# A change to a kernel

A Trainium2 kernel in raw Bass. Each change is traced through the code before it is run; then its result is given, and at the end why.

## The inputs

From the reference program:

~~~python
kernel_name = 'mk_cond_seq_d2_seqx_r8_93f5f1'
~~~

The reference program's inputs, by name, type and shape:

~~~text
x: float32 [32, 128, 128]
cond_2048: float32 [32, 256]
mask_BxS_ik0: int32 [32, 128]
mask_BxSx1_fk1: float32 [32, 128, 1]
L0_cond_norm_scale: float32 [128]
L0_cond_norm_bias: float32 [128]
L0_cond_Wq: float32 [128, 128]
L0_cond_bq: float32 [128]
L0_cond_Wk: float32 [128, 128]
L0_cond_bk: float32 [128]
L0_cond_Wv: float32 [128, 128]
L0_cond_bv: float32 [128]
L0_cond_film_emb_W: float32 [256, 256]
L0_cond_film_emb_b: float32 [256]
L0_cond_film_norm_scale: float32 [128]
L0_cond_film_norm_bias: float32 [128]
L0_cond_film_out_W: float32 [128, 128]
L0_cond_film_out_b: float32 [128]
L1_cond_ln_w: float32 [128]
L1_cond_ln_b: float32 [128]
L1_cond_Wq: float32 [128, 128]
L1_cond_bq: float32 [128]
L1_cond_Wk: float32 [128, 128]
L1_cond_bk: float32 [128]
L1_cond_Wv: float32 [128, 128]
L1_cond_bv: float32 [128]
L1_cond_W_emb: float32 [256, 256]
L1_cond_b_emb: float32 [256]
L1_cond_ln2_w: float32 [128]
L1_cond_ln2_b: float32 [128]
L1_cond_W_out: float32 [128, 128]
L1_cond_b_out: float32 [128]
~~~

## The kernel

This version passes the check below. Parts that the changes do not touch are left out, as marked.

~~~python
from contextlib import ExitStack
import concourse.bass as bass
from concourse import mybir
F32 = mybir.dt.float32
F16 = mybir.dt.float16
BF16 = mybir.dt.bfloat16
I32 = mybir.dt.int32
ALU = mybir.AluOpType
ACT = mybir.ActivationFunctionType
AX = mybir.AxisListType
NSEQ, T, D, E = 32, 128, 128, 256
HEADS = (16, 8)
G = 4
SPL = NSEQ // G
NSTEP = 2 * SPL
EPS = 1e-5
Q, K, V, O = range(4)
NV = 10
V_G1, V_B1, V_BS, V_BT, V_G2, V_B2 = range(4, NV)
def cond_attention(nc, x, cond, mask0, mask1, vectors, weights, emb_w, out):
    ctx = ExitStack()
    with ctx:
        def sb(name, shape, dt=F32):
            return ctx.enter_context(nc.sbuf_tensor(name, shape, dt))
        def two(name, shape, dt=F32):
            return [sb(f"{name}{p}", shape, dt) for p in (0, 1)]
        def sem(name):
            return ctx.enter_context(nc.semaphore(name))
        ident = sb("ident", [128, 128])
        ident16 = sb("ident16", [128, 128], F16)
# ... lines 31 to 36 left out
        w_raw = sb("w_raw", [128, 2, 4, 128])
# ... lines 38 to 52 left out
        bq_col = sb("bq_col", [128, 2])
# ... lines 54 to 70 left out
        film_a = sb("film_a", [128, 2 * NSEQ])
        film_b = sb("film_b", [128, 2 * NSEQ])
        xs = sb("xs", [128, NSTEP * G, 128])
# ... lines 74 to 79 left out
        xh_t = two("xh_t", [128, 512], F16)
        xl_t = two("xl_t", [128, 512], F16)
        q_nmax = two("q_nmax", [128, G * 16], F16)
        q_nmax_t = two("q_nmax_t", [64, 128], F16)
        eq_t = two("eq_t", [128, 512])
        k_nmax = two("k_nmax", [128, G])
        ek_t = two("ek_t", [128, 512])
        k_sum = two("k_sum", [128, G])
        k_rsum = two("k_rsum", [128, G])
        ekn_t = two("ekn_t", [128, 512])
        ek = two("ek", [128, 512])
# ... lines 91 to 98 left out
        yn = two("yn", [128, G, 128])
        u_t = two("u_t", [128, 512])
        tanh_t = two("tanh_t", [128, 512])
        h_t = two("h_t", [128, 512])
        bank = [ctx.enter_context(nc.psum_tensor(f"bank{b}", [128, 512], F32)) for b in range(8)]
        b_xt, b_q, b_k, b_v, b_kv, b_y0, b_y1, b_out = bank
        b_y = (b_y0, b_y1)
        x_copied = [sem(f"x_copied{i}") for i in (0, 1)]
        x_in = [sem(f"x_in{i}") for i in range(4)]
# ... lines 108 to 114 left out
        R = {n: sem("r_" + n) for n in setup.split()}
        RL = {n: [sem(f"r_{n}{l}") for l in (0, 1)]
              for n in "w_gain w_hi w_lo shift bias_ps bias_hi biases".split()}
        names = ("xsums xstat xadj xrstd xnorm xt xh xl qm qmax qmaxt qmaxT qc eq k kmax kexp krsum ekn ekt ek "
                 "v vs kv at y qrsum ynorm ysums ystat yadj yrstd z zt u th h out res dout")
        S = {n: sem("s_" + n) for n in names.split()}
        AHEAD = {n: 1 for n in "ekt ek kv at y qrsum ynorm ysums ystat yadj".split()}
        AHEAD.update({n: 2 for n in "yrstd z zt u th h out res".split()})
        def wait(eng, name, value):
            if isinstance(value, int) and value <= 0:
                return
            eng.wait_ge(S[name], value + AHEAD.get(name, 0))
        def wait_apart(eng, *pairs):
            on_register = [(name, eng.lower_val(value + AHEAD.get(name, 0))) for name, value in pairs
                           if not isinstance(value, int)]
            for name, value in pairs:
                if isinstance(value, int):
                    wait(eng, name, value)
            if on_register:
                eng.wait_ge(R["ones"], 1)
            for name, value in on_register:
                eng.wait_ge(S[name], value)
        def bodies(eng, body, extra):
            def single(t, extra=None):
                body(t, t // 2, t % 2, *[(s // SPL if 0 <= s < NSTEP else None) for s in (t + 1, t, t - 1, t - 2)],
                     extra=extra or (lambda point: None))
            single(0, extra)
            single(1)
            with eng.Fori(0, SPL // 2 - 1) as pair:
                for j in (0, 1):
                    body(pair * 2 + (2 + j), pair + 1, j, 0, 0, 0, 0)
            for t in (SPL, SPL + 1):
                single(t)
            with eng.Fori(0, SPL // 2 - 2) as pair:
                for j in (0, 1):
                    body(pair * 2 + (SPL + 2 + j), pair + (SPL // 2 + 1), j, 1, 1, 1, 1)
            for t in range(NSTEP - 2, NSTEP + 2):
                single(t)
        def cols(t, n):
            return bass.ds(t * n, n)
        def one(i):
            return slice(i * 128, (i + 1) * 128)
        def flat(ap):
            return ap.rearrange("p b d -> p (b d)")
        def by_seq(ap):
            return ap.rearrange("p (b d) -> p b d", b=G)
        block = ctx.enter_context(nc.Block())
        @block.sync
        def _(sp):
            def load_x(dst, g, n, s):
                sp.dma_start(dst, x[g * G:(g + n) * G].rearrange("b t d -> t b d")).then_inc(s, 16)
            load_x(x_now[0][:, :, :], 0, 1, x_now_in[0])
            sp.dma_start(w_raw[:, 0], weights[:, 0]).then_inc(w_in[0], 16)
            load_x(x_now[1][:, :, :], 1, 1, x_now_in[1])
            sp.wait_ge(R["mask_ones"], 1)
            for j in (0, 1):
                sp.dma_start(mask_rows[j:j + 1, :], ones_rows[:, j, :]).then_inc(mrow_in, 16)
            for name, n in AHEAD.items():
                sp.sem_inc(S[name], n)
            for i in range(3):
                load_x(xs[:, i * G:(i + 1) * G, :], i, 1, x_in[i])
            sp.dma_start(w_raw[:, 1], weights[:, 1]).then_inc(w_in[1], 16)
            load_x(xs[:, 3 * G:NSEQ, :], 3, SPL - 3, x_in[3])
            def copy(s, p, *written):
                wait_apart(sp, ("xsums", s - 1), ("xnorm", s - 1), *written)
                sp.dma_start(x_now[p][:, :, :], xs[:, cols(s, G), :]).then_inc(x_copied[p], 16)
            for i in (2, 3):
                sp.wait_ge(x_in[i], 16)
                copy(i, i % 2)
            with sp.Fori(0, SPL // 2 - 2) as pair:
                for j in (0, 1):
                    copy(pair * 2 + (4 + j), j)
            with sp.Fori(0, SPL // 2) as pair:
                for j in (0, 1):
                    copy(pair * 2 + (SPL + j), j, ("res", pair * 2 + (1 + j)))
            with sp.Fori(0, SPL // 2) as pair:
                for j in (0, 1):
                    wait_apart(sp, ("res", pair * 2 + (SPL + 1 + j)))
                    sp.dma_start(out[bass.ds((pair * 2 + j) * G, G)].rearrange("b t d -> t b d"),
                                 xs[:, cols(pair * 2 + (SPL + j), G), :]).then_inc(S["dout"], 16)
            sp.wait_ge(S["dout"], 16 * SPL)
        @block.gpsimd
        def _(pool):
            made = [0]
            def step(ins):
                made[0] += 1
                ins.then_inc(R["pool_link"], 1)
                pool.wait_ge(R["pool_link"], made[0])
            nc.gpsimd.memset(ones[:], 1.0).then_inc(R["ones"], 1)
            pool.wait_ge(R["ones"], 1)
            nc.gpsimd.memset(neg_half[:], -0.5)
            step(nc.gpsimd.affine_select(out=ident[:], in_=ones[:, 0:128], pattern=[[-1, 128]], base=0,
                                         channel_multiplier=1, compare_op=ALU.is_equal, fill=0.0))
            nc.gpsimd.tensor_copy(ident16[:], ident[:]).then_inc(R["ident"], 1)
            def shapes(l):
                h, dh = HEADS[l], 128 // HEADS[l]
                step(nc.gpsimd.affine_select(out=head_of[l][:], in_=ones[:, 0:h], pattern=[[-dh, h]], base=0,
                                             channel_multiplier=1, compare_op=ALU.is_ge, fill=0.0))
                step(nc.gpsimd.affine_select(out=head_of[l][:], in_=head_of[l][:], pattern=[[dh, h]], base=dh - 1,
                                             channel_multiplier=-1, compare_op=ALU.is_ge, fill=0.0))
                step(nc.gpsimd.affine_select(out=spread[l][:], in_=ones[0:G * h, :], pattern=[[1, 512]], base=0,
                                             channel_multiplier=-dh, compare_op=ALU.is_ge, fill=0.0))
                step(nc.gpsimd.affine_select(out=spread[l][:], in_=spread[l][:], pattern=[[-1, 512]], base=dh - 1,
                                             channel_multiplier=dh, compare_op=ALU.is_ge, fill=0.0))
                step(nc.gpsimd.tensor_copy(same_head[l][:, :].rearrange("c (h e) -> c h e", h=h),
                                           head_of[l][:, :].unsqueeze(2).broadcast_to([128, h, dh])))
                step(nc.gpsimd.tensor_copy(attn[l][0][:, :, 128:128 + h],
                                           head_of[l][:, :].unsqueeze(1).broadcast_to([128, G, h])))
                nc.gpsimd.tensor_copy(attn[l][1][:, :, 128:128 + h],
                                      head_of[l][:, :].unsqueeze(1).broadcast_to([128, G, h])
                                      ).then_inc(R[f"shapes{l}"], 1)
            def rstd(name, adj, rstd_, s):
                wait(pool, name + "adj", s + 1)
                nc.gpsimd.tensor_tensor(rstd_[:, :], adj[:, 1, :], neg_half[:, :], ALU.pow).then_inc(
                    S[name + "rstd"], 1)
            def norm(name, src, adj, rstd_, dst, s, done, *free):
                wait_apart(pool, (name + "rstd", s + 1), *free)
                for i in range(G):
                    last = nc.gpsimd.tensor_scalar(dst[:, i, :], src[:, i, :], adj[:, 0, i:i + 1], rstd_[:, i:i + 1],
                                                   ALU.add, ALU.mult)
                last.then_inc(S[done], 1)
            rstd("x", x_adj[0], x_rstd[0], 0)
            norm("x", x_now[0], x_adj[0], x_rstd[0], xn[0], 0, "xnorm")
            shapes(0)
            def body(t, m, p, n, a, b, c, extra=lambda point: None):
                q = 1 - p
                if c is not None:
                    rstd("y", y_adj[p], y_rstd[p], t - 2)
                    norm("y", by_seq(y_sb[p][:, :]), y_adj[p], y_rstd[p], yn[p], t - 2, "z",
                         ("zt", t - 3 if isinstance(t, int) else t - 2))
                if n is not None:
                    rstd("x", x_adj[q], x_rstd[q], t + 1)
                    norm("x", x_now[q], x_adj[q], x_rstd[q], xn[q], t + 1, "xnorm", ("xt", t))
                if a is not None:
                    wait_apart(pool, ("krsum", t + 1), ("ekt", t - 1))
                    for i in range(G):
                        last = nc.gpsimd.tensor_scalar(ekn_t[p][:, one(i)], ek_t[p][:, one(i)],
                                                       k_rsum[p][:, i:i + 1], 1.0, ALU.mult, ALU.mult)
                    last.then_inc(S["ekn"], 1)
                extra(0)
            bodies(pool, body, lambda point: shapes(1))
        @block.vector
        def _(dve):
            made = [0]
            def step(ins):
                made[0] += 1
                ins.then_inc(R["dve_link"], 1)
                dve.wait_ge(R["dve_link"], made[0])
            def stats(name, src, sums, stat, s):
                for i in range(G):
                    last = nc.vector.bn_stats(sums[:, i, :], src(i))
                last.then_inc(S[name + "sums"], 1)
                wait_apart(dve, (name + "sums", s + 1))
                for i in range(G):
                    last = nc.vector.bn_aggr(stat[:, i, :], sums[:, i, :])
                last.then_inc(S[name + "stat"], 1)
            def vec(l, v):
                return vec_cols[:, l * NV + v:l * NV + v + 1]
            def weights_of(l):
                dve.wait_ge(R["ones"], 1)
                dve.wait_ge(w_in[l], 16)
                nc.vector.tensor_scalar(w_gain[:, l], w_raw[:, l, 0:3], vec(l, V_G1), 1.0, ALU.mult,
                                        ALU.mult).then_inc(RL["w_gain"][l], 1)
                nc.vector.tensor_scalar(shift_rep[:, l, :], ones[:, 0:4], vec(l, V_B1), 1.0, ALU.mult,
                                        ALU.mult).then_inc(RL["shift"][l], 1)
            def low_parts(l):
                dve.wait_ge(RL["w_hi"][l], 1)
                nc.vector.tensor_tensor(w_lo[:, l], w_gain[:, l], w_hi[:, l], ALU.subtract).then_inc(RL["w_lo"][l], 1)
            def biases_of(l, ps, ps_bq):
                dve.wait_ge(RL["bias_ps"][l], 1)
                step(nc.vector.tensor_copy(bias_hi[:, l], ps[0:4, :]))
                step(nc.vector.tensor_scalar(bias_part[:, l], bias_hi[:, l], plus_minus[:, 0:1], 1.0, ALU.mult,
                                             ALU.mult))
                step(nc.vector.scalar_tensor_tensor(out=bias2[:, l].rearrange("r n d -> r (n d)"), in0=ps[0:4, :],
                                                    scalar=ident[0:4, 1:2], in1=bias_part[:, l], op0=ALU.mult,
                                                    op1=ALU.add))
                nc.vector.tensor_scalar(k_rows[:, l], bias2[:, l, K], ones_34[:, 0:1], 1.0, ALU.add, ALU.mult)
                nc.vector.tensor_tensor(bq_col[:, l:l + 1], ps_bq, vec(l, Q), ALU.add).then_inc(RL["biases"][l], 1)
            nc.vector.memset(ones16[:, :], 1.0).then_inc(R["ones16"], 1)
            nc.vector.memset(ones_rows[:, :, :], 1.0).then_inc(R["mask_ones"], 1)
            nc.vector.memset(mparts[:, 1, :], 0.0)
            dve.wait_ge(R["cols_ps"], 1)
            nc.vector.tensor_copy(vec_cols[:, :], b_xt[:, 0:2 * NV]).then_inc(R["cols"], 1)
            dve.wait_ge(R["cols"], 1)
            weights_of(0)
            dve.wait_ge(x_now_in[0], 16)
# ... lines 301 to 306 left out
            nc.vector.tensor_scalar(mparts[:, 3, :], mterm1[:, :], -576.0, 1.0, ALU.mult,
                                    ALU.mult).then_inc(R["mask_parts"], 1)
            step(nc.vector.tensor_reduce(n_valid[:, 0:1], valid_raw[:, :], AX.X, ALU.add))
            step(nc.vector.reciprocal(n_valid[:, 1:2], n_valid[:, 0:1]))
            step(nc.vector.tensor_scalar(n_valid[:, 2:3], n_valid[:, 1:2], 0.0, 1.0, ALU.mult, ALU.mult))
            nc.vector.tensor_scalar(valid0[:, :], valid_raw[:, :], n_valid[:, 2:3], None, ALU.add
                                    ).then_inc(R["valid0"], 1)
            dve.wait_ge(R["ident"], 1)
            nc.vector.tensor_tensor(ones_34[:, :], ident[0:4, 2:3], ident[0:4, 3:4], ALU.add)
            step(nc.vector.tensor_tensor(plus_minus[:, :], ident[0:4, 0:1], ident[0:4, 1:2], ALU.subtract))
# ... lines 317 to 321 left out
            stats("x", lambda i: x_now[1][:, i, :], x_sums[1], x_stat[1], 1)
            def extra_setup(point):
                if point == 0:
                    dve.wait_ge(cond_in, 16)
# ... lines 326 to 340 left out
            def film_columns():
                dve.wait_ge(R["film_ps"], 1)
                for l in (0, 1):
# ... lines 344 to 349 left out
                    step(nc.vector.scalar_tensor_tensor(out=film_3s[:, film], in0=sh, scalar=vec(l, V_BT),
                                                        in1=film_2s[:, film], op0=ALU.add, op1=ALU.add))
                    last = nc.vector.tensor_scalar(film_b[:, film], film_3s[:, film], 0.5, 1.0, ALU.mult, ALU.mult)
                last.then_inc(R["film"], 1)
            def body(t, m, p, n, a, b, c, extra=lambda point: None):
                q = 1 - p
                if a is not None:
                    wait(dve, "xh", t + 1)
                    wait(dve, "qc", t - 1)
                    nc.vector.tensor_tensor(xl_t[p][:, :], b_xt[:, :], xh_t[p][:, :], ALU.subtract
                                            ).then_inc(S["xl"], 1)
                extra(0)
                if b is not None:
                    wait(dve, "kv", t)
                    wait(dve, "y", t - 2 if isinstance(t, int) else t - 1)
                    nc.vector.tensor_tensor(attn[b][q][:, :, 0:128], by_seq(b_kv[:, :]),
                                            same_head[b][:, :].unsqueeze(1).broadcast_to([128, G, 128]),
                                            ALU.mult).then_inc(S["at"], 1)
                if a is not None:
                    h = HEADS[a]
                    wait(dve, "qm", t + 1)
                    nc.vector.tensor_reduce(q_nmax[p][:, 0:G * h], b_q[:, :].rearrange("t (g e) -> t g e", g=G * h),
                                            AX.X, ALU.max, negate=True).then_inc(S["qmax"], 1)
                    wait(dve, "k", t + 1)
                    wait(dve, "kexp", t - 1)
                    nc.vector.tensor_reduce(k_nmax[p][:, :], by_seq(b_k[:, :]), AX.X, ALU.max, negate=True
                                            ).then_inc(S["kmax"], 1)
                    wait(dve, "qmaxt", t + 1)
                    nc.vector.tensor_copy(q_nmax_t[p][0:G * h, :], b_q[0:G * h, 0:64].bitcast(F16)
                                          ).then_inc(S["qmaxT"], 1)
                extra(1)
                def k_reciprocal():
                    wait(dve, "kexp", t + 1)
                    wait(dve, "ekn", t - 1)
                    nc.vector.reciprocal(k_rsum[p][:, :], k_sum[p][:, :]).then_inc(S["krsum"], 1)
                if b is not None:
                    hb = HEADS[b]
                    wait(dve, "y", t)
                    for e in (0, 1):
                        last = nc.vector.reciprocal(
                            q_rsum[q][:, 2 * e:2 * e + 2, 0:hb],
                            b_y[e][:, 0:2 * (128 + hb)].rearrange("t (b e) -> t b e", b=2)[:, :, 128:128 + hb])
                    last.then_inc(S["qrsum"], 1)
                    wait(dve, "qrsum", t)
                    wait(dve, "z", t - 2)
                    for e in (0, 1):
                        last = nc.vector.tensor_tensor(
# ... lines 397 to 399 left out
                            q_rsum[q][:, 2 * e:2 * e + 2, 0:hb].unsqueeze(3).broadcast_to([128, 2, hb, 128 // hb]),
                            ALU.mult)
                    last.then_inc(S["ynorm"], 1)
                    if a is not None:
                        k_reciprocal()
                    wait(dve, "ynorm", t)
                    wait(dve, "yadj", t - 2 if isinstance(t, int) else t - 1)
                    stats("y", lambda i: y_sb[q][:, one(i)], y_sums[q], y_stat[q], t - 1)
                elif a is not None:
                    k_reciprocal()
                if c is not None:
                    wait(dve, "th", t - 1)
                    wait(dve, "out", t - 3 if isinstance(t, int) else t - 2)
                    nc.vector.scalar_tensor_tensor(out=h_t[p][:, :], in0=tanh_t[p][:, :], scalar=1.0,
                                                   in1=u_t[p][:, :], op0=ALU.add, op1=ALU.mult).then_inc(S["h"], 1)
                if not isinstance(t, int) or t + 2 < NSTEP:
                    dve.wait_ge(x_copied[p], (m + 1) * 16)
                    wait(dve, "xadj", t + 1)
                    stats("x", lambda i: x_now[p][:, i, :], x_sums[p], x_stat[p], t + 2)
                extra(2)
                if c is not None:
                    wait(dve, "out", t - 1)
                    if isinstance(t, int) and t in (2, 3, 4):
                        dve.wait_ge(x_in[t - 2], 16)
                    nc.vector.tensor_tensor(flat(xs[:, cols(t + (SPL - 2 if c == 0 else -2), G), :]), b_out[:, :],
                                            flat(xs[:, cols(t - 2, G), :]), ALU.add).then_inc(S["res"], 1)
            bodies(dve, body, extra_setup)
        @block.scalar
        def _(act):
            act.dma_start(vec_rows[:, :], vectors.rearrange("l v d -> (l v) d")).then_inc(vec_in, 16)
            act.dma_start(mask0_i[:, :], mask0).then_inc(mask_in, 16)
            act.dma_start(mask1_f[:, :], mask1.rearrange("b t one -> b (t one)")).then_inc(mask_in, 16)
            act.dma_start(bias_row[0:1], vectors[:, 0:4, :].rearrange("l v d -> l (v d)").unsqueeze(0)
                          ).then_inc(brow_in, 16)
            act.dma_start(cond_sb[:, :], cond).then_inc(cond_in, 16)
            act.dma_start(w_emb[:, :, :, :], emb_w).then_inc(emb_in, 16)
            def adjust(name, stat, adj, s):
                wait(act, name + "stat", s + 1)
                nc.scalar.activation(adj[:, 1, :], stat[:, :, 1], ACT.Copy, bias=EPS)
                nc.scalar.activation(adj[:, 0, :], stat[:, :, 0], ACT.Copy, scale=-1.0).then_inc(S[name + "adj"], 1)
            def high_parts(l):
                act.wait_ge(RL["w_gain"][l], 1)
                nc.scalar.copy(w_hi[:, l], w_gain[:, l]).then_inc(RL["w_hi"][l], 1)
            high_parts(0)
            adjust("x", x_stat[0], x_adj[0], 0)
            act.wait_ge(R["mask_parts"], 1)
            for l in (0, 1):
                for j in (0, 1):
                    act.dma_start(mask_rows[2 + j:3 + j, l * NSEQ * T:(l + 1) * NSEQ * T], mparts[:, 2 * l + j, :]
                                  ).then_inc(mrow_in, 16)
            act.wait_ge(R["valid_cols"], 1)
            act.wait_ge(RL["biases"][0], 1)
            def extra_setup(point):
                if point == 0:
                    act.wait_ge(R["cond_half"], 1)
                    nc.scalar.activation(cond_tanh[:, :], cond_half[:, :], ACT.Tanh).then_inc(R["cond_tanh"], 1)
                    high_parts(1)
                else:
                    act.wait_ge(RL["biases"][1], 1)
                    act.wait_ge(R["film"], 1)
            def body(t, m, p, n, a, b, c, extra=lambda point: None):
                q = 1 - p
                if n is not None:
                    adjust("x", x_stat[q], x_adj[q], t + 1)
                if b is not None:
                    wait(act, "ekt", t)
                    wait(act, "kv", t - 2 if isinstance(t, int) else t - 1)
                    nc.scalar.copy(ek[q][:, :], b_k[:, :]).then_inc(S["ek"], 1)
                if a is not None:
                    wait(act, "xt", t + 1)
                    wait(act, "qc", t - 1)
                    nc.scalar.copy(xh_t[p][:, :], b_xt[:, :]).then_inc(S["xh"], 1)
                extra(0)
                if c is not None:
                    wait(act, "zt", t - 1)
                    wait(act, "h", t - 3 if isinstance(t, int) else t - 2)
                    for i in range(G):
                        col = (t - 2) * G + i
                        last = nc.scalar.activation(u_t[p][:, one(i)], b_out[:, one(i)],
                                                    ACT.Identity, bias=film_b[:, bass.ds(col, 1)],
                                                    scale=film_a[:, bass.ds(col, 1)])
                    last.then_inc(S["u"], 1)
                if a is not None:
                    wait(act, "kmax", t + 1)
                    wait(act, "ekn", t - 1)
                    for i in range(G):
                        last = nc.scalar.activation(ek_t[p][:, one(i)], b_k[:, one(i)],
                                                    ACT.Exp, bias=k_nmax[p][:, i:i + 1],
                                                    accum_out=k_sum[p][:, i:i + 1])
                    last.then_inc(S["kexp"], 1)
                if c is not None:
                    wait(act, "u", t - 1)
                    nc.scalar.activation(tanh_t[p][:, :], u_t[p][:, :], ACT.Tanh).then_inc(S["th"], 1)
                if a is not None:
                    wait(act, "v", t + 1)
                    wait(act, "kv", t - 1)
                    for i in range(G):
                        last = nc.scalar.activation(v_sb[p][:, one(i)], b_v[:, one(i)],
                                                    ACT.Copy, scale=valid[:, bass.ds(t * G + i, 1)])
                    last.then_inc(S["vs"], 1)
                    wait(act, "qc", t + 1)
                    wait(act, "y", t - 1)
                    nc.scalar.activation(eq_t[p][:, :], b_q[:, :], ACT.Exp, bias=bq_col[:, a:a + 1]
                                         ).then_inc(S["eq"], 1)
                if b is not None:
                    adjust("y", y_stat[q], y_adj[q], t - 1)
                extra(1)
            bodies(act, body, extra_setup)
        @block.tensor
        def _(pe):
            mm = nc.tensor.matmul
            def bias_products(l, ps, ps_bq):
                pe.wait_ge(brow_in, 16)
                pe.wait_ge(w_in[l], 16)
                pe.wait_ge(RL["shift"][l], 1)
                mm(ps[0:4, :], ones[0:1, 0:4], bias_row[0:1, l], start=True, stop=False)
                mm(ps[0:4, 0:384], shift_rep[:, l, :], w_raw[:, l, 0:3].rearrange("c n d -> c (n d)"),
                   start=False, stop=True)
                mm(ps_bq, w_raw[:, l, Q], shift_rep[:, l, 0:1], start=True, stop=True).then_inc(RL["bias_ps"][l], 1)
            pe.wait_ge(R["ident"], 1)
            pe.wait_ge(vec_in, 16)
            nc.tensor.transpose(b_xt[:, 0:2 * NV], vec_rows[:, :], ident[0:2 * NV, 0:2 * NV]).then_inc(R["cols_ps"], 1)
            bias_products(0, b_q, b_v[:, 0:1])
            pe.wait_ge(R["valid0"], 1)
            nc.tensor.transpose(b_kv[:, 0:32], valid0[:, :], ident[0:32, 0:32])
            nc.tensor.transpose(b_kv[:, 32:64], mask1_f[:, :], ident[0:32, 0:32]).then_inc(R["valid_ps"], 1)
            pe.wait_ge(R["cols"], 1)
            pe.wait_ge(RL["biases"][0], 1)
            pe.wait_ge(RL["w_lo"][0], 1)
            pe.wait_ge(R["shapes0"], 1)
            pe.wait_ge(R["ones16"], 1)
            pe.wait_ge(mrow_in, 96)
            def extra_setup(point):
                if point == 0:
                    bias_products(1, b_kv, b_y1[:, 0:1])
                else:
# ... lines 536 to 552 left out
                    pe.wait_ge(R["shapes1"], 1)
            def add_bias(ps, l, n, stop=False):
                mm(by_seq(ps[:, :]), ones16[:, :], bias2[0:2, l, n].unsqueeze(1).broadcast_to([2, G, 128]),
                   start=True, stop=stop)
            def body(t, m, p, n, a, b, c, extra=lambda point: None):
                q = 1 - p
                if b is not None:
                    wait(pe, "ekn", t)
                    wait(pe, "kexp", t)
                    for i in range(G):
                        last = nc.tensor.transpose(b_k[:, one(i)], ekn_t[q][:, one(i)], ident[:, :])
                    last.then_inc(S["ekt"], 1)
                if a is not None:
                    wait(pe, "xnorm", t + 1)
                    wait(pe, "xl", t)
                    for i in range(G):
                        last = nc.tensor.transpose(b_xt[:, one(i)], xn[p][:, i, :], ident[:, :])
                    last.then_inc(S["xt"], 1)
                if b is not None:
                    wait(pe, "ek", t)
                    wait(pe, "vs", t)
                    wait(pe, "at", t - 1)
                    for i in range(G):
                        l, r = (v_sb[q], ek[q]) if b == 0 else (ek[q], v_sb[q])
                        last = mm(b_kv[:, one(i)], l[:, one(i)], r[:, one(i)], start=True, stop=True)
                    last.then_inc(S["kv"], 1)
                if a is not None:
                    wh, wl = w_hi[:, a], w_lo[:, a]
                    wait(pe, "xh", t + 1)
                    wait(pe, "eq", t)
                    add_bias(b_q, a, Q)
                    for i in range(G):
                        last = mm(b_q[:, one(i)], xh_t[p][:, one(i)], wh[:, Q], start=False, stop=(i == G - 1))
                    last.then_inc(S["qm"], 1)
                if c is not None:
                    wait(pe, "z", t - 1)
                    wait(pe, "res", t - 2)
                    for i in range(G):
                        last = nc.tensor.transpose(b_out[:, one(i)], yn[p][:, i, :], ident[:, :])
                    last.then_inc(S["zt"], 1)
                if a is not None:
                    wait(pe, "ek", t)
                    mm(b_k[:, :], k_rows[:, a], mask_rows[:, cols(t, G * T)], start=True, stop=False)
                    mm(b_k[:, :], wh[:, K], xh_t[p][:, :], start=False, stop=False)
                    mm(b_k[:, :], wl[:, K], xh_t[p][:, :], start=False, stop=False)
                    wait(pe, "xl", t + 1)
                    mm(b_k[:, :], wh[:, K], xl_t[p][:, :], start=False, stop=True).then_inc(S["k"], 1)
                extra(0)
                if b is not None:
                    w = 128 + HEADS[b]
                    wait(pe, "at", t)
                    wait(pe, "eq", t)
                    wait(pe, "ynorm", t - 1)
                    for i in range(G):
                        o = (i % 2) * w
                        last = mm(b_y[i // 2][:, o:o + w], eq_t[q][:, one(i)], attn[b][q][:, i, :],
                                  start=True, stop=True)
                    last.then_inc(S["y"], 1)
                if a is not None:
                    h = HEADS[a]
                    wait(pe, "vs", t)
                    add_bias(b_v, a, V)
                    for i in range(G):
                        mm(b_v[:, one(i)], xh_t[p][:, one(i)], wh[:, V], start=False, stop=False)
                        mm(b_v[:, one(i)], xh_t[p][:, one(i)], wl[:, V], start=False, stop=False)
                        last = mm(b_v[:, one(i)], xl_t[p][:, one(i)], wh[:, V], start=False, stop=(i == G - 1))
                    last.then_inc(S["v"], 1)
                    wait_apart(pe, ("qmax", t + 1))
                    nc.tensor.transpose(b_q[0:G * h, 0:64].bitcast(F16), q_nmax[p][:, 0:G * h], ident16[:, :]
                                        ).then_inc(S["qmaxt"], 1)
                    wait(pe, "qmaxT", t + 1)
                    mm(b_q[:, :], wh[:, Q], xh_t[p][:, :], start=True, stop=False)
                    mm(b_q[:, :], wl[:, Q], xh_t[p][:, :], start=False, stop=False)
                    mm(b_q[:, :], wh[:, Q], xl_t[p][:, :], start=False, stop=False)
                    for i in range(G):
                        last = mm(b_q[:, one(i)], spread[a][:, one(i)], q_nmax_t[p][0:G * h, :], start=False,
                                  stop=(i == G - 1))
                    last.then_inc(S["qc"], 1)
                extra(1)
                if c is not None:
                    wait(pe, "u", t - 1)
                    wait(pe, "h", t - 1)
                    add_bias(b_out, c, O)
                    for i in range(G):
                        last = mm(b_out[:, one(i)], h_t[p][:, one(i)], w_raw[:, c, O], start=False, stop=(i == G - 1))
                    last.then_inc(S["out"], 1)
            bodies(pe, body, extra_setup)
_VECTORS = [["bq", "bk", "bv", "film_out_b", "norm_scale", "norm_bias", "film_emb_b", "film_norm_scale",
             "film_norm_bias"],
            ["bq", "bk", "bv", "b_out", "ln_w", "ln_b", "b_emb", "ln2_w", "ln2_b"]]
_WEIGHTS = [["Wq", "Wk", "Wv", "film_out_W"], ["Wq", "Wk", "Wv", "W_out"]]
_EMB = ["film_emb_W", "W_emb"]
def kernel(**inputs):
# ... lines 646 to 648 left out
    def of(l, name):
        return _np.asarray(inputs[f"L{l}_cond_{name}"])
# ... lines 651 to 661 left out
    for name, value in given.items():
        a = _np.ascontiguousarray(value)
        arrays[f"in_{name}_dram"] = a
        aps[name] = nc.dram_tensor(f"in_{name}_dram", a.shape, mybir.dt.from_np(a.dtype), kind="ExternalInput").ap()
    out = nc.dram_tensor("out_0_dram", (NSEQ, T, D), F32, kind="ExternalOutput").ap()
# ... lines 667 to 671 left out
~~~

## The check

Each version is built for the chip and then run in the instruction-level simulator with its race detector on. The run must end, and the outputs must be finite and agree with the reference within bounds. A version can fail by a data race, a semaphore race, a deadlock, NaN or inf, wrong values, a read of memory that it has not written, or a refusal by the build. The simulator fills memory that was never written with NaN and refuses most reads of bytes that still belong to an earlier tile.

## Change 1, to the kernel above

~~~diff
--- before.py
+++ after.py
@@ -118,14 +118,12 @@
         names = ("xsums xstat xadj xrstd xnorm xt xh xl qm qmax qmaxt qmaxT qc eq k kmax kexp krsum ekn ekt ek "
                  "v vs kv at y qrsum ynorm ysums ystat yadj yrstd z zt u th h out res dout")
         S = {n: sem("s_" + n) for n in names.split()}
-        AHEAD = {n: 1 for n in "ekt ek kv at y qrsum ynorm ysums ystat yadj".split()}
-        AHEAD.update({n: 2 for n in "yrstd z zt u th h out res".split()})
         def wait(eng, name, value):
             if isinstance(value, int) and value <= 0:
                 return
-            eng.wait_ge(S[name], value + AHEAD.get(name, 0))
+            eng.wait_ge(S[name], value)
         def wait_apart(eng, *pairs):
-            on_register = [(name, eng.lower_val(value + AHEAD.get(name, 0))) for name, value in pairs
+            on_register = [(name, eng.lower_val(value)) for name, value in pairs
                            if not isinstance(value, int)]
             for name, value in pairs:
                 if isinstance(value, int):
@@ -136,19 +134,17 @@
                 eng.wait_ge(S[name], value)
         def bodies(eng, body, extra):
             def single(t, extra=None):
-                body(t, t // 2, t % 2, *[(s // SPL if 0 <= s < NSTEP else None) for s in (t + 1, t, t - 1, t - 2)],
+                body(t, t // 2, t % 2, *[(s // SPL if 0 <= s < NSTEP else None) for s in (t + 1, t, t - 1, t - 2, t - 3)],
                      extra=extra or (lambda point: None))
+            def loop(first, end, layer):
+                with eng.Fori(0, (end - first) // 2) as pair:
+                    for j in (0, 1):
+                        body(pair * 2 + (first + j), pair + first // 2, j, *[layer] * 5)
             single(0, extra)
-            single(1)
-            with eng.Fori(0, SPL // 2 - 1) as pair:
-                for j in (0, 1):
-                    body(pair * 2 + (2 + j), pair + 1, j, 0, 0, 0, 0)
-            for t in (SPL, SPL + 1):
+            for t in range(1, 4):
                 single(t)
-            with eng.Fori(0, SPL // 2 - 2) as pair:
-                for j in (0, 1):
-                    body(pair * 2 + (SPL + 2 + j), pair + (SPL // 2 + 1), j, 1, 1, 1, 1)
-            for t in range(NSTEP - 2, NSTEP + 2):
+            loop(4, SPL, 0)
+            for t in range(SPL, NSTEP + 3):
                 single(t)
         def cols(t, n):
             return bass.ds(t * n, n)
@@ -169,8 +165,6 @@
             sp.wait_ge(R["mask_ones"], 1)
             for j in (0, 1):
                 sp.dma_start(mask_rows[j:j + 1, :], ones_rows[:, j, :]).then_inc(mrow_in, 16)
-            for name, n in AHEAD.items():
-                sp.sem_inc(S[name], n)
             for i in range(3):
                 load_x(xs[:, i * G:(i + 1) * G, :], i, 1, x_in[i])
             sp.dma_start(w_raw[:, 1], weights[:, 1]).then_inc(w_in[1], 16)
@@ -236,12 +230,12 @@
             rstd("x", x_adj[0], x_rstd[0], 0)
             norm("x", x_now[0], x_adj[0], x_rstd[0], xn[0], 0, "xnorm")
             shapes(0)
-            def body(t, m, p, n, a, b, c, extra=lambda point: None):
+            def body(t, m, p, n, a, b, c, d, extra=lambda point: None):
                 q = 1 - p
                 if c is not None:
                     rstd("y", y_adj[p], y_rstd[p], t - 2)
                     norm("y", by_seq(y_sb[p][:, :]), y_adj[p], y_rstd[p], yn[p], t - 2, "z",
-                         ("zt", t - 3 if isinstance(t, int) else t - 2))
+                         ("zt", t - 3))
                 if n is not None:
                     rstd("x", x_adj[q], x_rstd[q], t + 1)
                     norm("x", x_now[q], x_adj[q], x_rstd[q], xn[q], t + 1, "xnorm", ("xt", t))
@@ -351,7 +345,7 @@
                                                         in1=film_2s[:, film], op0=ALU.add, op1=ALU.add))
                     last = nc.vector.tensor_scalar(film_b[:, film], film_3s[:, film], 0.5, 1.0, ALU.mult, ALU.mult)
                 last.then_inc(R["film"], 1)
-            def body(t, m, p, n, a, b, c, extra=lambda point: None):
+            def body(t, m, p, n, a, b, c, d, extra=lambda point: None):
                 q = 1 - p
                 if a is not None:
                     wait(dve, "xh", t + 1)
@@ -361,27 +355,29 @@
                 extra(0)
                 if b is not None:
                     wait(dve, "kv", t)
-                    wait(dve, "y", t - 2 if isinstance(t, int) else t - 1)
+                    wait(dve, "y", t - 2)
                     nc.vector.tensor_tensor(attn[b][q][:, :, 0:128], by_seq(b_kv[:, :]),
                                             same_head[b][:, :].unsqueeze(1).broadcast_to([128, G, 128]),
                                             ALU.mult).then_inc(S["at"], 1)
                 if a is not None:
                     h = HEADS[a]
-                    wait(dve, "qm", t + 1)
-                    nc.vector.tensor_reduce(q_nmax[p][:, 0:G * h], b_q[:, :].rearrange("t (g e) -> t g e", g=G * h),
-                                            AX.X, ALU.max, negate=True).then_inc(S["qmax"], 1)
                     wait(dve, "k", t + 1)
                     wait(dve, "kexp", t - 1)
                     nc.vector.tensor_reduce(k_nmax[p][:, :], by_seq(b_k[:, :]), AX.X, ALU.max, negate=True
                                             ).then_inc(S["kmax"], 1)
+                    wait(dve, "qm", t + 1)
+                    nc.vector.tensor_reduce(q_nmax[p][:, 0:G * h], b_q[:, :].rearrange("t (g e) -> t g e", g=G * h),
+                                            AX.X, ALU.max, negate=True).then_inc(S["qmax"], 1)
+                if d is not None:
+                    wait(dve, "th", t - 2)
+                    wait(dve, "out", t - 3)
+                    nc.vector.scalar_tensor_tensor(out=h_t[q][:, :], in0=tanh_t[q][:, :], scalar=1.0,
+                                                   in1=u_t[q][:, :], op0=ALU.add, op1=ALU.mult).then_inc(S["h"], 1)
+                if a is not None:
                     wait(dve, "qmaxt", t + 1)
                     nc.vector.tensor_copy(q_nmax_t[p][0:G * h, :], b_q[0:G * h, 0:64].bitcast(F16)
                                           ).then_inc(S["qmaxT"], 1)
                 extra(1)
-                def k_reciprocal():
-                    wait(dve, "kexp", t + 1)
-                    wait(dve, "ekn", t - 1)
-                    nc.vector.reciprocal(k_rsum[p][:, :], k_sum[p][:, :]).then_inc(S["krsum"], 1)
                 if b is not None:
                     hb = HEADS[b]
                     wait(dve, "y", t)
@@ -390,6 +386,11 @@
                             q_rsum[q][:, 2 * e:2 * e + 2, 0:hb],
                             b_y[e][:, 0:2 * (128 + hb)].rearrange("t (b e) -> t b e", b=2)[:, :, 128:128 + hb])
                     last.then_inc(S["qrsum"], 1)
+                if a is not None:
+                    wait(dve, "kexp", t + 1)
+                    wait(dve, "ekn", t - 1)
+                    nc.vector.reciprocal(k_rsum[p][:, :], k_sum[p][:, :]).then_inc(S["krsum"], 1)
+                if b is not None:
                     wait(dve, "qrsum", t)
                     wait(dve, "z", t - 2)
                     for e in (0, 1):
@@ -400,29 +401,20 @@
                             q_rsum[q][:, 2 * e:2 * e + 2, 0:hb].unsqueeze(3).broadcast_to([128, 2, hb, 128 // hb]),
                             ALU.mult)
                     last.then_inc(S["ynorm"], 1)
-                    if a is not None:
-                        k_reciprocal()
                     wait(dve, "ynorm", t)
-                    wait(dve, "yadj", t - 2 if isinstance(t, int) else t - 1)
+                    wait(dve, "yadj", t - 2)
                     stats("y", lambda i: y_sb[q][:, one(i)], y_sums[q], y_stat[q], t - 1)
-                elif a is not None:
-                    k_reciprocal()
-                if c is not None:
-                    wait(dve, "th", t - 1)
-                    wait(dve, "out", t - 3 if isinstance(t, int) else t - 2)
-                    nc.vector.scalar_tensor_tensor(out=h_t[p][:, :], in0=tanh_t[p][:, :], scalar=1.0,
-                                                   in1=u_t[p][:, :], op0=ALU.add, op1=ALU.mult).then_inc(S["h"], 1)
                 if not isinstance(t, int) or t + 2 < NSTEP:
                     dve.wait_ge(x_copied[p], (m + 1) * 16)
                     wait(dve, "xadj", t + 1)
                     stats("x", lambda i: x_now[p][:, i, :], x_sums[p], x_stat[p], t + 2)
                 extra(2)
-                if c is not None:
-                    wait(dve, "out", t - 1)
-                    if isinstance(t, int) and t in (2, 3, 4):
-                        dve.wait_ge(x_in[t - 2], 16)
-                    nc.vector.tensor_tensor(flat(xs[:, cols(t + (SPL - 2 if c == 0 else -2), G), :]), b_out[:, :],
-                                            flat(xs[:, cols(t - 2, G), :]), ALU.add).then_inc(S["res"], 1)
+                if d is not None:
+                    wait(dve, "out", t - 2)
+                    if isinstance(t, int) and t in (3, 4, 5):
+                        dve.wait_ge(x_in[t - 3], 16)
+                    nc.vector.tensor_tensor(flat(xs[:, cols(t + (SPL - 3 if d == 0 else -3), G), :]), b_out[:, :],
+                                            flat(xs[:, cols(t - 3, G), :]), ALU.add).then_inc(S["res"], 1)
             bodies(dve, body, extra_setup)
         @block.scalar
         def _(act):
@@ -457,28 +449,27 @@
                 else:
                     act.wait_ge(RL["biases"][1], 1)
                     act.wait_ge(R["film"], 1)
-            def body(t, m, p, n, a, b, c, extra=lambda point: None):
+            def body(t, m, p, n, a, b, c, d, extra=lambda point: None):
                 q = 1 - p
                 if n is not None:
                     adjust("x", x_stat[q], x_adj[q], t + 1)
                 if b is not None:
                     wait(act, "ekt", t)
-                    wait(act, "kv", t - 2 if isinstance(t, int) else t - 1)
+                    wait(act, "kv", t - 2)
                     nc.scalar.copy(ek[q][:, :], b_k[:, :]).then_inc(S["ek"], 1)
                 if a is not None:
                     wait(act, "xt", t + 1)
                     wait(act, "qc", t - 1)
                     nc.scalar.copy(xh_t[p][:, :], b_xt[:, :]).then_inc(S["xh"], 1)
                 extra(0)
-                if c is not None:
-                    wait(act, "zt", t - 1)
-                    wait(act, "h", t - 3 if isinstance(t, int) else t - 2)
-                    for i in range(G):
-                        col = (t - 2) * G + i
-                        last = nc.scalar.activation(u_t[p][:, one(i)], b_out[:, one(i)],
-                                                    ACT.Identity, bias=film_b[:, bass.ds(col, 1)],
-                                                    scale=film_a[:, bass.ds(col, 1)])
-                    last.then_inc(S["u"], 1)
+                if b is not None:
+                    wait(act, "qc", t)
+                    wait(act, "y", t - 2)
+                    nc.scalar.activation(eq_t[q][:, :], b_q[:, :], ACT.Exp, bias=bq_col[:, b:b + 1]
+                                         ).then_inc(S["eq"], 1)
+                if d is not None:
+                    wait(act, "u", t - 2)
+                    nc.scalar.activation(tanh_t[q][:, :], u_t[q][:, :], ACT.Tanh).then_inc(S["th"], 1)
                 if a is not None:
                     wait(act, "kmax", t + 1)
                     wait(act, "ekn", t - 1)
@@ -488,8 +479,14 @@
                                                     accum_out=k_sum[p][:, i:i + 1])
                     last.then_inc(S["kexp"], 1)
                 if c is not None:
-                    wait(act, "u", t - 1)
-                    nc.scalar.activation(tanh_t[p][:, :], u_t[p][:, :], ACT.Tanh).then_inc(S["th"], 1)
+                    wait(act, "zt", t - 1)
+                    wait(act, "h", t - 3)
+                    for i in range(G):
+                        col = (t - 2) * G + i
+                        last = nc.scalar.activation(u_t[p][:, one(i)], b_xt[:, one(i)],
+                                                    ACT.Identity, bias=film_b[:, bass.ds(col, 1)],
+                                                    scale=film_a[:, bass.ds(col, 1)])
+                    last.then_inc(S["u"], 1)
                 if a is not None:
                     wait(act, "v", t + 1)
                     wait(act, "kv", t - 1)
@@ -497,10 +494,6 @@
                         last = nc.scalar.activation(v_sb[p][:, one(i)], b_v[:, one(i)],
                                                     ACT.Copy, scale=valid[:, bass.ds(t * G + i, 1)])
                     last.then_inc(S["vs"], 1)
-                    wait(act, "qc", t + 1)
-                    wait(act, "y", t - 1)
-                    nc.scalar.activation(eq_t[p][:, :], b_q[:, :], ACT.Exp, bias=bq_col[:, a:a + 1]
-                                         ).then_inc(S["eq"], 1)
                 if b is not None:
                     adjust("y", y_stat[q], y_adj[q], t - 1)
                 extra(1)
@@ -554,7 +547,7 @@
             def add_bias(ps, l, n, stop=False):
                 mm(by_seq(ps[:, :]), ones16[:, :], bias2[0:2, l, n].unsqueeze(1).broadcast_to([2, G, 128]),
                    start=True, stop=stop)
-            def body(t, m, p, n, a, b, c, extra=lambda point: None):
+            def body(t, m, p, n, a, b, c, d, extra=lambda point: None):
                 q = 1 - p
                 if b is not None:
                     wait(pe, "ekn", t)
@@ -564,7 +557,7 @@
                     last.then_inc(S["ekt"], 1)
                 if a is not None:
                     wait(pe, "xnorm", t + 1)
-                    wait(pe, "xl", t)
+                    wait(pe, "u", t - 2)
                     for i in range(G):
                         last = nc.tensor.transpose(b_xt[:, one(i)], xn[p][:, i, :], ident[:, :])
                     last.then_inc(S["xt"], 1)
@@ -577,26 +570,20 @@
                         last = mm(b_kv[:, one(i)], l[:, one(i)], r[:, one(i)], start=True, stop=True)
                     last.then_inc(S["kv"], 1)
                 if a is not None:
+                    h = HEADS[a]
                     wh, wl = w_hi[:, a], w_lo[:, a]
                     wait(pe, "xh", t + 1)
-                    wait(pe, "eq", t)
-                    add_bias(b_q, a, Q)
-                    for i in range(G):
-                        last = mm(b_q[:, one(i)], xh_t[p][:, one(i)], wh[:, Q], start=False, stop=(i == G - 1))
-                    last.then_inc(S["qm"], 1)
-                if c is not None:
-                    wait(pe, "z", t - 1)
-                    wait(pe, "res", t - 2)
-                    for i in range(G):
-                        last = nc.tensor.transpose(b_out[:, one(i)], yn[p][:, i, :], ident[:, :])
-                    last.then_inc(S["zt"], 1)
-                if a is not None:
                     wait(pe, "ek", t)
                     mm(b_k[:, :], k_rows[:, a], mask_rows[:, cols(t, G * T)], start=True, stop=False)
                     mm(b_k[:, :], wh[:, K], xh_t[p][:, :], start=False, stop=False)
                     mm(b_k[:, :], wl[:, K], xh_t[p][:, :], start=False, stop=False)
                     wait(pe, "xl", t + 1)
                     mm(b_k[:, :], wh[:, K], xl_t[p][:, :], start=False, stop=True).then_inc(S["k"], 1)
+                    wait(pe, "eq", t)
+                    add_bias(b_q, a, Q)
+                    for i in range(G):
+                        last = mm(b_q[:, one(i)], xh_t[p][:, one(i)], wh[:, Q], start=False, stop=(i == G - 1))
+                    last.then_inc(S["qm"], 1)
                 extra(0)
                 if b is not None:
                     w = 128 + HEADS[b]
@@ -608,8 +595,16 @@
                         last = mm(b_y[i // 2][:, o:o + w], eq_t[q][:, one(i)], attn[b][q][:, i, :],
                                   start=True, stop=True)
                     last.then_inc(S["y"], 1)
-                if a is not None:
-                    h = HEADS[a]
+                if c is not None:
+                    wait(pe, "z", t - 1)
+                    wait(pe, "xl", t + 1 if a is not None else t)
+                    for i in range(G):
+                        last = nc.tensor.transpose(b_xt[:, one(i)], yn[p][:, i, :], ident[:, :])
+                    last.then_inc(S["zt"], 1)
+                if a is not None:
+                    wait_apart(pe, ("qmax", t + 1))
+                    nc.tensor.transpose(b_q[0:G * h, 0:64].bitcast(F16), q_nmax[p][:, 0:G * h], ident16[:, :]
+                                        ).then_inc(S["qmaxt"], 1)
                     wait(pe, "vs", t)
                     add_bias(b_v, a, V)
                     for i in range(G):
@@ -617,9 +612,6 @@
                         mm(b_v[:, one(i)], xh_t[p][:, one(i)], wl[:, V], start=False, stop=False)
                         last = mm(b_v[:, one(i)], xl_t[p][:, one(i)], wh[:, V], start=False, stop=(i == G - 1))
                     last.then_inc(S["v"], 1)
-                    wait_apart(pe, ("qmax", t + 1))
-                    nc.tensor.transpose(b_q[0:G * h, 0:64].bitcast(F16), q_nmax[p][:, 0:G * h], ident16[:, :]
-                                        ).then_inc(S["qmaxt"], 1)
                     wait(pe, "qmaxT", t + 1)
                     mm(b_q[:, :], wh[:, Q], xh_t[p][:, :], start=True, stop=False)
                     mm(b_q[:, :], wl[:, Q], xh_t[p][:, :], start=False, stop=False)
@@ -629,12 +621,12 @@
                                   stop=(i == G - 1))
                     last.then_inc(S["qc"], 1)
                 extra(1)
-                if c is not None:
-                    wait(pe, "u", t - 1)
-                    wait(pe, "h", t - 1)
-                    add_bias(b_out, c, O)
-                    for i in range(G):
-                        last = mm(b_out[:, one(i)], h_t[p][:, one(i)], w_raw[:, c, O], start=False, stop=(i == G - 1))
+                if d is not None:
+                    wait(pe, "h", t - 2)
+                    wait(pe, "res", t - 3)
+                    add_bias(b_out, d, O)
+                    for i in range(G):
+                        last = mm(b_out[:, one(i)], h_t[q][:, one(i)], w_raw[:, d, O], start=False, stop=(i == G - 1))
                     last.then_inc(S["out"], 1)
             bodies(pe, body, extra_setup)
 _VECTORS = [["bq", "bk", "bv", "film_out_b", "norm_scale", "norm_bias", "film_emb_b", "film_norm_scale",
~~~

### Trace

1. The diff, hunk by hunk:
   - `AHEAD` and the `sp.sem_inc` presets go, so waits use raw counts.
   - `bodies` adds argument `d` (stage t-3), a loop over t=4..7 and singles for 0..3 and 8..18.
   - Pool: the `zt` wait becomes t-3.
   - DVE: `kmax` comes before `qmax`, `h` works on stage t-3 with parity q, `krsum` moves, and `res` works on t-3.
   - ACT: `eq` works on t-1, `th` on t-3, and `u` reads `b_xt`.
   - PE: the `b_xt` wait is now `u`, `k` precedes `qm`, `zt` writes `b_xt` after `y`, `qmaxt` precedes `v`, and `out` works on t-3.

2. Do raw counts still hold in the loop? `loop(4, SPL, 0)` has two trips and covers t=4..7. The smallest register value is t-3=1, so no negative value arises. With `pair + first // 2`, m is 2, 2, 3, 3. `x_copied[p]` is awaited at (m+1)*16; at t=6 that is 64, the copies of s=2,4,6,8 on parity 0. The copy for s=8 waits for `res` 1, made in DVE body 3. That is consistent.

3. Does the stage shift keep `h` and `th` on the right buffers? At t=5, q=0, ACT waits `u` 3 and writes `tanh_t[0]` for sequence 2, whose `u_t[0]` was written in body 4 with p=0. DVE waits `th` 3 and writes `h_t[0]`, and PE waits `h` 3 and reads `h_t[q]`. The overwrite of `u_t[1]` at t=5 waits `h` 2, which covers sequence 1. The older `tanh_t[0]` reader, `h` of sequence 0, is covered by body 4's `h` 1 wait on ACT. These agree.

4. Is `eq` late by one body a hazard? ACT waits `qc` t and `y` t-2 before writing `eq_t[q]`. The previous user of that buffer is y of sequence t-3, count t-2. PE's next bank write, `add_bias(b_q, a, Q)`, waits `eq` t. The transpose into `b_q` waits `qmax` t+1, and the full product waits `qmaxT` t+1. The bank is guarded at each turn.

5. Bank `b_xt` now has two writers. In body t, `xt` waits `u` t-2. At t=3 that is `u` 1, made in body 2, after `zt` of sequence 0. At t=1 and t=2 the value is not positive and the wait is skipped, but PE already passed `wait(pe, "xl", t + 1)` before `k` in the body before, and xl itself waits `xh`. So the old readers are done. `zt` in the same body waits `xl` t+1, which covers both xh and xl of sequence t. At t=16 there is no `xt`, but PE waits `vs` 16. ACT issues that after `u` of sequence 13, and the Trainium skill's "PSUM — Partial Sum Buffer" page calls the ScalarE queue strict FIFO. No unguarded reader is seen there.

6. Other banks:
   - `b_k`: `ekt` waits `kexp` t, and `k` waits `ek` t.
   - `b_kv` waits `at` t-1, `b_v` waits `vs` t, and `b_y` waits `ynorm` t-1.
   - `b_out` waits `res` t-3, the count of sequence t-4.

   In the steady bodies `b_out` has no other reader, because `u` no longer uses it. Lines 536 to 552 of the PE setup are left out; nothing is concluded from them.

7. SBUF reuse by middle trip t=6:
   - `xh_t[0]` waits `qc` 5, covering sequence 4.
   - `ekn_t[0]` waits `ekt` 5, and `v_sb[0]` waits `kv` 5.
   - `ek[1]` waits `kv` 4, and `attn[0][1]` waits `y` 4.
   - `yn[0]` waits `zt` 3, covering sequence 2.
   - `y_sb[1]` waits `z` 4, covering sequence 3.

   All match the reader two uses back. In `xs`, `res` at t=3 waits `x_in[0]`. At t=6 `x_in[3]` is covered through the `x_copied` chain, since SP waited for `x_in[3]` before copy 3.

8. Is there a cycle within one steady body? PE order is ekt, xt, kv, k, qm, y, zt, qmaxt, v, qc, out. ACT order is xadj, ek, xh, eq, th, kexp, u, vs, yadj. `zt` needs `z` t-1 from Pool's first part, which needs `yadj` of the previous body. `u` needs that `zt`, and `vs` needs `v`. `h` on DVE needs `th`, which needs only the previous body's `u`. `qmaxT` follows `h`, and `qc` follows `qmaxT`. `out` needs `h` of this body and `res` of the previous one. No cycle closes in steady state.

9. Do the tail counts exist? `NSTEP` = 16. `a` is set for t=0..15, `c` for t=2..17 and `d` for t=3..18. For `out` at t=18, `h` 16 exists and `res` 15 exists. For `eq` at t=16, `qc` 16 exists. For `th` at t=18, `u` 16 exists.

10. The remaining tail wait is `wait(pe, "xl", t + 1 if a is not None else t)` before `zt`. Only DVE's `.then_inc(S["xl"], 1)` under `if a is not None` raises that semaphore, once per body for t=0..15, so its final value is 16.
    - t=15: the value is 16, met.
    - t=16: `a` is None, so the value is 16, met.
    - t=17: `c` is (17-2)//8 = 1, so the block runs; `a` is None and the value is 17.

    Could a preset supply the seventeenth? `xl` was never in `AHEAD`, and the presets are gone anyway. `single(17)` passes a plain integer, so `wait` issues `wait_ge(S["xl"], 17)`. Nothing can meet it.

11. The consequence: PE stops before the transpose of sequence 15. `zt` stays at 15, so ACT's `wait(act, "zt", 16)` in body 17 never passes. `u`, `th`, `h`, `out` and `res` for the last sequence do not come. DVE stops in body 18 or before, and SP waits for `res` 16 for the last output.

12. Weighing: the t=17 wait for 17 against a total of 16 is certain on every schedule. The bank and buffer checks in steps 3 to 7 found no race that would be met earlier. The forecast is a hang near the end of the run.

Verdict before the run: it deadlocks (chance of passing: 3 in 100).

### Result

The version deadlocked.

~~~text
DeadlockException: Deadlock detected!
simulate(): machine quiescent with 14 timeline(s) still parked — deadlock:
  The program has branches, so an instruction said to be still to come may never run.
  Core 0: PE is stuck at I-3159 (Matmult, kernel.py:602): s_xl (Sem158) is 16 and must be >= 17. Everything found on this core that adds to it has run; DVE I-1335 (TensorTensor, kernel.py:353) is the last in program order.
  Core 0: SP is stuck at I-3200 (FusedRegOps, just before kernel.py:187): s_res (Sem189) is 14 and must be >= 15. DVE I-1402 (TensorTensor, kernel.py:416) would add 1, but DVE is stuck at it; 1 more instruction would add to it.
  Core 0: PL is stuck at I-3191 (EventSemaphore, just after kernel.py:227): barrier_Pool_Activation_PE_DVE_SP_gather (Sem96) is 0 and must be >= 4. SP I-3188 (Drain) would add 1, but comes 11 instructions after I-3200, where SP is stuck; 3 more instructions would add to it.
  Core 0: DVE is stuck at I-1402 (TensorTensor, kernel.py:416): s_out (Sem188) is 14 and must be >= 15. PE
~~~

## Trying a fix

Step 10 found it: PE at I-3159 needs `s_xl` 17 and only 16 come, set by `t + 1 if a is not None else t`. A repair must guard `b_xt` against `u`'s read of the body before: at t=17 neither `xt` nor `vs` does, so a cap at 16 would race.

~~~diff
--- before.py
+++ after.py
@@ -598,5 +598,5 @@
                 if c is not None:
                     wait(pe, "z", t - 1)
-                    wait(pe, "xl", t + 1 if a is not None else t)
+                    wait(pe, "u", t - 2)
                     for i in range(G):
                         last = nc.tensor.transpose(b_xt[:, one(i)], yn[p][:, i, :], ident[:, :])
~~~

Before `zt`, PE has already waited for `xl` t+1 in `k` wherever `a` is set, and for 16 by body 15. The new wait asks `u` for 14 at t=16 and 15 at t=17, each made by ACT one body earlier, so it closes no cycle. The main risk is a fault after the old stop or in the left-out setup lines; the recount of the tail shows none. Chance of passing: 86 in 100.

The patched version passed the check.

The run confirms that waiting for `u` t-2 ends the hang; it was not run on a chip. The patch cures the fault and gives up no overlap: where `a` is set, `k` and `xt` have already waited for `xl` t+1 and `u` t-2. The try's "a cap at 16 would race" is false: `z` 16 already orders `u` 15 before `zt` of body 17, so the new wait is redundant there.

## Why change 1 failed

A wait may ask only for a count that the code makes: `xl` ends at `NSTEP`, 16. That comes from arithmetic on the printed lines. Before the change the last transposes went to `b_out`, and `zt` waited for `z` and `res` with no wait on `xl`.

At t=17 the other reader of `b_xt`, `u` of sequence 14 in ACT's body 16, is ordered by `z` 16. Pool makes it after `yadj` 16, which ACT issues after that `u`.

A chip would hang too: the Trainium skill's "Debugging Trainium Hangs" lists unsatisfiable semaphore waits as a cause.

The trace in hindsight. The verdict was right, and step 10 decided it.

Step 11 is false in "SP waits for `res` 16 for the last output". SP stands at `res` 15, the output at pair 3, j 0 (6 + 8 + 1), with the count at 14. The same step's list of what never comes for "the last sequence" leaves out `out` and `res` of sequence 14, also blocked because `out` follows the stuck transpose in body 17. DVE stops in body 17, inside the step's "body 18 or before".

Step 5 treated the tail only at t=16.

To carry over. When a stage of a software pipeline gains a wait on an earlier stage's semaphore, count that semaphore's total increments and compare it with the value asked in each drain body, where the producer no longer runs.
